# A change to a kernel

A Trainium2 kernel in raw Bass. Each change is traced through the code before it is run; then its result is given, and at the end why.

## The inputs

From the reference program:

~~~python
kernel_name = 'mk_cond_resid_d4_seqx_r8_5b4a4c'
~~~

The reference program's inputs, by name, type and shape:

~~~text
x: float32 [8, 128, 512]
itok_B_0_15: int32 [8]
itok_B_0_7: int32 [8]
itok_B_0_4: int32 [8]
itok_B_2_6: int32 [8]
L0_cond_weight: float32 [16, 512, 512]
L1_cond_W: float32 [512, 512]
L1_cond_Wr: float32 [8, 512]
L1_cond_A: float32 [8, 16, 512]
L1_cond_B: float32 [8, 512, 16]
L2_cond_weight: float32 [512, 512]
L2_cond_bias: float32 [512]
L2_cond_lora_A: float32 [5, 512, 32]
L2_cond_lora_B: float32 [512, 32]
L3_cond_W_gate: float32 [1376, 512]
L3_cond_W_up: float32 [1376, 512]
L3_cond_W_down: float32 [512, 1376]
L3_cond_A_gate: float32 [1, 16, 16, 512]
L3_cond_B_gate: float32 [1, 16, 1376, 16]
L3_cond_A_up: float32 [1, 16, 16, 512]
L3_cond_B_up: float32 [1, 16, 1376, 16]
L3_cond_A_down: float32 [1, 16, 16, 1376]
L3_cond_B_down: float32 [1, 16, 512, 16]
~~~

## The kernel

This version passes the check below. Parts that the changes do not touch are left out, as marked.

~~~python
from contextlib import ExitStack
import concourse.bass as bass
from concourse import mybir
F32 = mybir.dt.float32
F32R = mybir.dt.float32r
I32 = mybir.dt.int32
U32 = mybir.dt.uint32
ALU = mybir.AluOpType
ACT = mybir.ActivationFunctionType
P = 128
B, S, D = 8, 128, 512
C = D // P
T = B * S
H = 2
HB = B // H
HT = T // H
# ... lines 17 to 21 left out
FC = 11
LANG_BIAS = 5.0
SCALING1 = 2.0
SCALING = 0.5
BANK = 512
KC = C - 1
# ... lines 28 to 33 stand in the diff
                              wgu, agu, sel, bgu, wd, ad, bd, out):
    ctx = ExitStack()
    with ctx:
        base = (nc.sbuf_base + 31) // 32 * 32
        def at(name, off, shape, dt=F32):
            return nc.alloc_sbuf_tensor_at(name, [P, *shape], dt, offset=base + off)
        KB = 1024
        o_xf, o_xb, o_act = 0, 16 * KB, 48 * KB
        o_xa = o_act
        o_w0 = o_act + 32 * KB
# ... lines 44 to 46 left out
        o_raw = o_wgu + 16 * KB
        o_slot2 = o_raw + 16 * KB
        o_bst = o_slot2 + 8 * KB
        o_tp = o_bst + 8 * KB
        o_ad = o_tp + 8 * KB
# ... lines 52 to 76 left out
        t3_sel = at("t3_sel", o_act + 68 * KB, [2, 2, P])
        t3_st = at("t3_st", o_tp, [2, T], F32R)
        bgu_raw = [at(f"bgu_raw{i}", off, [2, B // 2, 2, P]) for i, off in enumerate([o_slot2, o_act + 44 * KB])]
        bgu_st = [at(f"bgu_st{i}", o_bst + i * 4 * KB, [B // 2, 2, P], F32R) for i in range(2)]
        wgu_raw = [at(f"wgu_raw{i}", o_raw + i * 4 * KB, [C, 2, P]) for i in range(4)]
        xt = [at(f"xt{i}", o_xa + i * 8 * KB, [2, 2, HT], F32R) for i in range(3)]
        tx = [at(f"tx{i}", o_act + (52 + 4 * i) * KB, [HB, 2, S]) for i in range(4)]
        s_tmp = at("s_tmp", o_ad + 6 * KB, [4, 2, P])
        part = [[at(f"part{g}_{k}", o_act + (72 + 8 * g + 2 * k) * KB, [HT]) for k in range(4)] for g in range(2)]
# ... lines 86 to 115 stand in the diff
            for k in shape:
                n *= k
            t = at(name, m[0], shape, dt)
            m[0] += (n + 31) // 32 * 32
# ... lines 120 to 124 left out
        bias_sb = own("bias_sb", [C])
        lo_rows16 = own("lo_rows16", [1])
        lang_i = own("lang_i", [B], I32)
        lang_f = own("lang_f", [B])
# ... lines 129 to 138 stand in the diff
        lang_bias = own("lang_bias", [B, E])
        logits = own("logits", [HB, E])
        top_v = own("top_v", [HB, 8])
        top_i = own("top_i", [HB, 8], U32)
# ... lines 143 to 148 left out
        bank = [ctx.enter_context(nc.psum_tensor(f"bank{i}", [P, BANK], F32)) for i in range(8)]
        def sem(name):
            return ctx.enter_context(nc.semaphore(name))
# ... lines 152 to 161 left out
        wd_in = [sem(f"wd_in{o}") for o in range(C)]
# ... lines 163 to 171 left out
        main_done = sem("main_done")
        p1_done, p5_done, p6_done, p7_done = sem("p1_done"), sem("p5_done"), sem("p6_done"), sem("p7_done")
        c11_ready, c12_ready, c21_ready, c22_ready = (sem(n) for n in (
            "c11_ready", "c12_ready", "c21_ready", "c22_ready"))
# ... lines 176 to 185 stand in the diff
        x_hi, t2_hi, t3_copied, t3_hi = sem("x_hi"), sem("t2_hi"), sem("t3_copied"), sem("t3_hi")
        t3_sel_step = sem("t3_sel_step")
        sel_copied, t2_uv_hi, td_copied = sem("sel_copied"), sem("t2_uv_hi"), sem("td_copied")
        bgu_hi, silu_done = sem("bgu_hi"), sem("silu_done")
# ... lines 190 to 194 left out
        hg_lo, x_sum, x_lo = sem("hg_lo"), sem("x_sum"), sem("x_lo")
        t2_lo, t3_lo = sem("t2_lo"), sem("t3_lo")
        t2_uv_lo, hi_lo_copied = sem("t2_uv_lo"), sem("hi_lo_copied")
        bgu_ready, act_mul = sem("bgu_ready"), sem("act_mul")
        bd_ready, td_lo, x3_sum = sem("bd_ready"), sem("td_lo"), sem("x3_sum")
# ... lines 200 to 207 left out
        def by_batch(tokens):
            return tokens.rearrange("p (b s) -> p b s", s=S)
        def x_f_tokens(o, cols):
            return x_f[:, cols.start // S:cols.stop // S, o]
# ... lines 212 to 228 left out
        def t3_block(h, g, par):
            rows = slice(64 * par, 64 * par + 64)
            dst = t3_st[rows, g, h * HT:(h + 1) * HT].rearrange("p (q b s) -> p q b s", b=2, s=S)
            src = t3_bank(h, g)[rows, 0:2 * S].rearrange("p (q s) -> p q s", s=S)
            return dst[:, :, par], src
        def t3_bank(h, g):
            return bank[((7, 6), (3, 7))[h][g]]
        def td_block(h, par):
            rows = slice(64 * par, 64 * par + 64)
            dst = td_st[rows, h * HT:(h + 1) * HT].rearrange("p (q b s) -> p q b s", b=2, s=S)
# ... lines 239 to 251 stand in the diff
                    (b[1, 0][0], b21_hl[:, 0], b21_hl[:, 1]),
                    (b[0, 0][0], t1_hi[:], b[0, 0][1]),
                    (t2_f[:], t2_hi_r[:], t2_lo_r[:]),
                    (b[1, 1][0], b22_hi[:], b[1, 1][1]),
                    (b[0, 1][0], t3_hi_r[:], b[0, 1][1]),
                    (b[1, 0][0], t4_hi[:], b[1, 0][1]))[k]
        def weights_of(k):
            a = {(d, i): (pair_wd(wd_raw, d, i), pair_wd(wd_lo, d, i)) for d in range(2) for i in range(2)}
            return ((a[0, 0][0], a11_hi[:], a11_lo[:]),
                    (a[0, 1][0], a12_hl[:, 0], a12_hl[:, 1]),
                    (s1_f[:], s1_hi[:], s1_lo[:]),
                    (a[0, 0][0], s2_hi[:], a[0, 0][1]),
                    (a[0, 1][0], s4_hi[:], a[0, 1][1]),
# ... lines 265 to 271 stand in the diff
            return (n // 2 * 2 + 1, n % 2), (n // 2 * 2 + 2, n % 2)
        F_ORDER = [*range(1, FC), 0]
        def raw_slot(fc):
            return F_ORDER.index(fc) % 4
        def raw_uses(fc):
            return F_ORDER.index(fc) // 4 + 1
        def wgu_block(n, i, first, end):
            fc, g = rows_of(n)[i]
            return wgu_raw[raw_slot(fc)][:, first:end, g]
# ... lines 281 to 288 left out
        def bgu_count(n, i):
            return 2 * n + i + 1
# ... lines 291 to 294 left out
        def wc_views(n, part_of):
            w = wc[1 - n % 2]
            if part_of == 0:
                src, rows = wgu_block(n, 0, 0, C).rearrange("p (k c) m -> p k c m", k=2), slice(A11, A12 + 1)
            elif part_of == 1:
                src, rows = s_tmp[:], slice(S1, S4 + 1)
            else:
                src, rows = wgu_block(n, 1, 2, C).unsqueeze(1), slice(A22, A22 + 1)
# ... lines 303 to 310 left out
        def _(sp):
# ... lines 312 to 318 left out
            for c in range(C):
                sp.dma_start(w0_raw[0][:, c], w0[adapter0[0]][:, c * D:(c + 1) * D]).then_inc(w0c_in[c], 16)
            for b in range(1, B):
                adapter = adapter0[b]
                if b >= 2:
                    sp.dma_start(x_f[:, b], xT[b]).then_inc(x_in[b], 16)
                if b == W0_RING:
                    sp.wait_ge(l0_tm, 1)
                if b > W0_RING:
                    sp.wait_ge(w0_raw_used, b - W0_RING)
                    sp.wait_ge(w0_lo, KC * (b - W0_RING))
                for k, (first, end) in enumerate(((0, 2), (2, 3), (3, 4))):
                    sp.dma_start(w0_raw[b % W0_RING][:, first:end],
                                 w0[adapter][:, first * D:end * D]).then_inc(w0_in[b % W0_RING][k], 16)
                if b == 2:
                    sp.dma_start(aw1_raw[:], aw1).then_inc(aw1_in, 16)
                    sp.dma_start(lang_i[:], ids1.partition_broadcast(P)).then_inc(lang_in, 16)
            for o in range(C):
                sp.dma_start(w1_raw[:, o], w1[:, o]).then_inc(w1_in[o], 16)
            sp.dma_start(b1_raw[:], b1).then_inc(b1_in, 16)
            adapter2 = ids_of(ids2, a2.shape[0] - 1)
            adapter3 = ids_of(ids3, agu.shape[0] - 1)
            sp.wait_ge(w0_raw_used, 6)
            sp.wait_ge(w0_lo, KC * 6)
            sp.dma_start(w2_raw[:], w2).then_inc(w2_in, 16)
            for b in range(B):
                sp.dma_start(a2_raw[:, b], a2[adapter2[b]]).then_inc(a2_in, 16)
            sp.dma_start(b2_raw[:], b2).then_inc(b2_in, 16)
            sp.dma_start(bias_sb[:], bias2).then_inc(bias_in, 16)
            sp.wait_ge(l0_tm, 8)
            sp.wait_ge(l0_tr, 8)
            sp.dma_start(sel_raw[:], sel).then_inc(sel_in, 16)
            for b in range(B):
                sp.dma_start(agu_raw[:, b], agu[adapter3[b]]).then_inc(agu_in, 16)
            def load_wgu(fc):
                sp.dma_start(wgu_raw[raw_slot(fc)][:], wgu[fc]).then_inc(wgu_in[raw_slot(fc)], 16)
            def load_bgu(p):
                raw, landed = bgu_raw[bgu_place(p)], bgu_in[bgu_place(p)]
                for b in range(B):
# ... lines 358 to 362 left out
                    else:
                        sp.dma_start(raw[rows, 0, b // 2], bgu[adapter3[b], 0]).then_inc(landed, 16)
            sp.wait_ge(w12_lo, nth["w2_3"])
# ... lines 366 to 370 left out
            sp.wait_ge(l2_tm, 2)
            for b in range(B):
                sp.dma_start(ad_raw[:, b], ad[adapter3[b]]).then_inc(ad_in, 16)
            sp.wait_ge(main_done, 16)
            load_bgu(1)
            for p in range(1, PAIRS + 1):
                sp.wait_ge(bgu_ready, bgu_count(2 * p - 1, 1))
                if p > 1:
                    load_bgu(p)
                if p < PAIRS:
# ... lines 381 to 397 stand in the diff
        def _(pool):
            pool.memset(ident[:], 0.0).then_inc(const_step, 1)
            pool.wait_ge(const_step, 1)
            pool.affine_select(out=ident[:], in_=ident[:], compare_op=ALU.not_equal, fill=1.0, base=0,
                               pattern=[[-1, P]], channel_multiplier=1).then_inc(ident_ready, 1)
            pool.iota(iota_e[:], [[1, E]], base=0, channel_multiplier=0,
# ... lines 404 to 410 left out
            for g in range(2):
                for j in range(HB):
                    rows = slice(32 * j, 32 * j + 32)
                    first = 64 * (j % 2)
# ... lines 415 to 419 left out
            for j in range(HB):
                rows = slice(32 * j, 32 * j + 32)
                first = 64 * (j % 2)
# ... lines 423 to 428 left out
            def form_s(n):
                for fc, _ in rows_of(n):
                    pool.wait_ge(wgu_in[raw_slot(fc)], 16 * raw_uses(fc))
                if n == 0:
                    pool.wait_ge(l2_tm, H)
                else:
                    pool.wait_ge(wc_lo, 3 * n - 1)
                (a11, a12), (a21, a22) = ((wgu_block(n, i, 0, 2), wgu_block(n, i, 2, C)) for i in range(2))
                pool.tensor_tensor(s_tmp[:, 0], a21, a22, ALU.add).then_inc(s_formed, 1)
                pool.tensor_tensor(s_tmp[:, 2], a11, a21, ALU.subtract).then_inc(s_formed, 1)
                pool.wait_ge(s_formed, 4 * n + 1)
                pool.tensor_tensor(s_tmp[:, 1], s_tmp[:, 0], a11, ALU.subtract).then_inc(s_formed, 1)
                pool.wait_ge(s_formed, 4 * n + 3)
                pool.tensor_tensor(s_tmp[:, 3], a12, s_tmp[:, 1], ALU.subtract).then_inc(s_formed, 1)
            for n in range(STEPS):
                form_s(n)
# ... lines 445 to 475 stand in the diff
                return act.activation(dst, src, ACT.Copy)
            def split_hi(name):
                s, n = split_source[name]
                act.wait_ge(s, n)
                raw, hi, _ = split_views(name)
                high(hi, raw).then_inc(w12_hi, 1)
            def copy_y0(b):
# ... lines 483 to 485 left out
                act.activation(y0[b % 2][:], bank[b % 2][:], ACT.Copy).then_inc(y0_copied, 1)
            def x1_high(b):
                cols = slice(b * S, (b + 1) * S)
                act.wait_ge(x1_sum, b + 1)
                high(xb[:, 0, :, cols], x_f[:, b]).then_inc(x1_hi, 1)
            def x0_high(b):
                act.wait_ge(x_in[b], 16)
                high(xa[:, 0, 1:C, b * S:(b + 1) * S], x_f[:, b, 1:C]).then_inc(x0_hi, 1)
            for b in range(2):
                act.dma_start(x_f[:, b], xT[b]).then_inc(x_in[b], 16)
            for b in range(1, B):
# ... lines 497 to 499 left out
                for k in range(KC):
# ... lines 501 to 503 left out
                    high(w0_hl[b % W0_RING][:, 0, k], w0_raw[b % W0_RING][:, 1 + k]).then_inc(w0_hi, 1)
# ... lines 505 to 517 left out
            def hg_high(h):
                act.wait_ge(l1_tr, h + 1)
                high(hg_hl[:, 0, h * HT:(h + 1) * HT], bank[0][:]).then_inc(hg_hi, 1)
            def x_high(l, h, o):
# ... lines 522 to 525 left out
                high(by_batch(dst), x_f_tokens(o, cols)).then_inc(x_hi, 1)
# ... lines 527 to 538 left out
            def t2_uv_high(h):
                act.wait_ge(l2_tm, h + 1)
                high(uv[0:2 * R2, h * HT:(h + 1) * HT], bank[h][0:2 * R2]).then_inc(t2_uv_hi, 1)
            def t2_high(h):
                act.wait_ge(t2_done, h + 1)
                high(t2_st[:, h * HT:(h + 1) * HT], bank[2 + h][:]).then_inc(t2_hi, 1)
            def wc_high(n, part_of):
                src, hi, _ = wc_views(n, part_of)
                if part_of == 0:
                    if n >= 2:
                        act.wait_ge(c21_ready, n - 1)
                    for fc, _ in rows_of(n):
                        act.wait_ge(wgu_in[raw_slot(fc)], 16 * raw_uses(fc))
                elif part_of == 1:
                    act.wait_ge(s_formed, 4 * (n + 1))
                high(hi, src).then_inc(wc_hi, 1)
            def bgu_high(n, i):
# ... lines 556 to 561 left out
                high(st, raw).then_inc(bgu_hi, 1)
            def xt_high(k):
# ... lines 564 to 566 left out
                high(xt_views(k)[0], tx[k][:]).then_inc(xt_hi, 1)
            t2_uv_high(0)
            act.wait_ge(sel_in, 16)
            high(sel_r[:], sel_raw[:, 0:3 * P].rearrange("p (g m) -> p g m", g=3)).then_inc(sel_copied, 1)
# ... lines 571 to 583 left out
            def t3_copy(h):
                act.wait_ge(l3_tm, h + 1)
                high(t3_sb[:, h], bank[3][:, h * S:(h + 1) * S]).then_inc(t3_copied, 1)
            def t3_high(h):
                act.wait_ge(t3_done, h + 1)
                act.wait_ge(t3_zeroed, 1)
                for g, par in T3_BLOCKS:
                    dst, src = t3_block(h, g, par)
                    high(dst, src).then_inc(t3_hi, 1)
            def copy_part(n, k):
# ... lines 594 to 597 left out
                high(part[n % 2][k][:], bank[4 * (n % 2) + b][:]).then_inc(part_copied[n % 2], 1)
            def silu(p, k):
                i, h = c_place(k)
                fc = rows_of(2 * p)[i][0]
                act.wait_ge(c_added, 8 * p + k + 1)
                act.activation(act_f[:, fc, h * HT:(h + 1) * HT], part[0][C_PART[k]][:], ACT.Silu).then_inc(silu_done, 1)
            def tokens_high(k):
                src, hi, _ = tokens_of(k)
                if k == 0:
                    act.wait_ge(c22_ready, STEPS - 1)
                    act.wait_ge(act_mul, 4 * PAIRS)
                elif k == 1:
                    act.wait_ge(c12_ready, STEPS)
                elif k < 4:
                    act.wait_ge(dt_formed, k - 1)
# ... lines 613 to 655 stand in the diff
            def td_high(h):
                act.wait_ge(td_done, h + 1)
                act.wait_ge(td_zeroed, 1)
                for par in range(2):
                    dst, src = td_block(h, par)
                    high(dst, src).then_inc(td_hi, 1)
# ... lines 662 to 690 left out
            for n in range(2, STEPS):
                p, g = divmod(n, 2)
                more = n + 1 < STEPS
# ... lines 694 to 709 left out
                if not more:
                    silu(p, 0)
                elif g == 0:
                    for k in (0, 1):
                        silu(p, k)
                copy_part(n, 3)
                if more:
                    for i in range(2):
# ... lines 718 to 750 stand in the diff
            def low(dst, src, hi):
                return dve.tensor_tensor(dst, src, hi.bitcast(F32), ALU.subtract)
            def split_lo(name):
                raw, hi, lo = split_views(name)
                dve.wait_ge(w12_hi, nth[name])
                if name == "b2":
                    low(hi[64:P], raw[64:P], hi[64:P]).then_inc(w12_lo, 1)
                else:
                    low(lo, raw, hi).then_inc(w12_lo, 1)
            def x1_add(b):
                dve.wait_ge(l0_tr, b + 1)
                dve.tensor_tensor(x_f[:, b], bank[2 + b % 2][:].rearrange("p (c t) -> p c t", c=C),
                                  x_f[:, b], ALU.add).then_inc(x1_sum, 1)
            def x1_low(b):
                cols = slice(b * S, (b + 1) * S)
                dve.wait_ge(x1_hi, b + 1)
                low(xb[:, 1, :, cols], x_f[:, b], xb[:, 0, :, cols]).then_inc(x1_lo, 1)
# ... lines 768 to 785 left out
            def x0_low(b):
                cols = slice(b * S, (b + 1) * S)
                dve.wait_ge(x0_hi, b)
                low(xa[:, 1, 1:C, cols], x_f[:, b, 1:C], xa[:, 0, 1:C, cols]).then_inc(x0_lo, 1)
# ... lines 790 to 897 left out
            def wc_low(n, part_of):
                src, hi, lo = wc_views(n, part_of)
                dve.wait_ge(wc_hi, 3 * n + part_of + 1)
                low(lo, src, hi).then_inc(wc_lo, 1)
            def bgu_low(n, i):
                raw, st = bgu_views(n, i)
                dve.wait_ge(bgu_hi, bgu_count(n, i))
                low_rows(st, raw).then_inc(bgu_ready, 1)
# ... lines 906 to 920 left out
            def xt_low(k):
                hi, lo = xt_views(k)
                dve.wait_ge(xt_hi, k + 1)
                low(lo, tx[k][:], hi).then_inc(xt_lo, 1)
# ... lines 925 to 945 left out
            def t3_low(h):
                if h == 0:
                    dve.wait_ge(hi_lo_copied, 1)
                for i, (g, par) in enumerate(T3_BLOCKS):
                    dst, src = t3_block(h, g, par)
                    dve.wait_ge(t3_hi, 4 * h + i + 1)
                    dve.scalar_tensor_tensor(out=dst, in0=dst.bitcast(F32),
                                             scalar=hi_lo[64 * par:64 * par + 64, 0:1],
                                             in1=src, op0=ALU.mult, op1=ALU.add).then_inc(t3_lo, 1)
            def add_c(n, k):
# ... lines 956 to 959 left out
                dve.tensor_tensor(dst[:], bank[4 * (n % 2) + b][:], dst[:], ALU.add).then_inc(c_added, 1)
            def act_product(p, k):
# ... lines 962 to 964 left out
                dve.wait_ge(c_added, 8 * p + 4 + k + 1)
                dve.tensor_tensor(dst, part[1][C_PART[k]][:], dst, ALU.mult).then_inc(act_mul, 1)
            def odd_product(h):
                dst = act_f[:, 0, h * HT:(h + 1) * HT]
                dve.wait_ge(silu_done, 4 * PAIRS + h + 1)
                dve.wait_ge(c_added, 8 * PAIRS + 2 + h + 1)
                dve.tensor_tensor(dst, part[0][C_PART[2 + h]][:], dst, ALU.mult).then_inc(act_mul, 1)
            def form_down_t(k):
# ... lines 973 to 1019 stand in the diff
            def td_low(h):
                dve.wait_ge(td_hi, 2 * h + 2)
                for par in range(2):
# ... lines 1023 to 1034 stand in the diff
            t3_low(0)
            bgu_low(0, 1)
            for part_of in (1, 2):
                wc_low(1, part_of)
# ... lines 1039 to 1055 left out
            for n in range(2, STEPS):
                p, g = divmod(n, 2)
                more = n + 1 < STEPS
# ... lines 1059 to 1070 left out
                    act_product(p, 0)
                if more:
                    for part_of in (1, 2):
                        wc_low(n + 1, part_of)
# ... lines 1075 to 1080 stand in the diff
                    for i in range(2):
                        bgu_low(n + 1, i)
# ... lines 1083 to 1116 stand in the diff
                for k, src in enumerate(srcs):
                    ins = pe.transpose(dst[:, k * P:(k + 1) * P], src, ident[:])
                return ins
            def transpose_y0(b):
# ... lines 1121 to 1123 left out
                transposes(bank[2 + b % 2], [y0[b % 2][:, c * P:(c + 1) * P] for c in range(C)]).then_inc(l0_tr, 1)
# ... lines 1125 to 1172 left out
            def base(l, h, o):
# ... lines 1174 to 1250 left out
            def lora3(dst, n, i, h):
                g = rows_of(n)[i][1]
                for q in range(2):
                    pair = 2 * h + q
                    ins = pe.matmul(dst[:, q * 2 * S:(q + 1) * 2 * S], bgu_views(n, i)[1][:, pair],
                                    t3_st[:, g, pair * 2 * S:(pair + 1) * 2 * S], start=False, stop=(q == 1),
                                    skip_group_check=True)
# ... lines 1258 to 1263 left out
            def product(dst, n, a, x, start, stop):
                w = wc[1 - n % 2]
                for c in range(2):
                    hi, lo = w[:, 0, a, c], w[:, 1, a, c]
# ... lines 1268 to 1304 left out
            def p3(n):
                _, _, y, _ = banks_of(n)
                pe.wait_ge(part_copied[n % 2], parts(n, 1))
                if n == 0:
                    pe.wait_ge(x_lo, x_splits(2, 1, C - 1))
# ... lines 1310 to 1321 left out
            def p4(n):
                _, _, _, z = banks_of(n)
                pe.wait_ge(wc_lo, 3 * n + 3)
# ... lines 1325 to 1327 left out
            def lora_z_x(n):
                x, _, _, z = banks_of(n)
                pe.wait_ge(bgu_ready, bgu_count(n, 1))
                lora3(z, n, 1, 0).then_inc(c21_ready, 1)
# ... lines 1332 to 1371 left out
            def down_ranks(i):
                fc = F_ORDER[i]
                for h in range(H):
                    pe.wait_ge(act_mul, 2 * i + h + 1 if i == FC - 1 else 2 * (FC - 1))
# ... lines 1376 to 1405 stand in the diff
                    pair_cols = slice(first, first + 2 * S)
                    dst = down_bank(i)[:, first - cols.start:first - cols.start + 2 * S]
                    ins = pe.matmul(dst, bd_st[:, first // (2 * S), o * P:(o + 1) * P],
                                    td_st[:, pair_cols], start=False, stop=(pair_cols.stop == cols.stop),
                                    skip_group_check=True)
                ins.then_inc(down_done, 1)
            def spread_ranks(h):
                pe.wait_ge(td_copied, h + 1)
                for q in range(2):
                    ins = pe.matmul(bank[2 + h][:, q * S:(q + 1) * S], td_sel[:, q], td_sb[:, h], start=True,
                                    stop=True)
                ins.then_inc(td_done, 1)
            pe.wait_ge(ad_in, 16 * B)
            pe.wait_ge(td_banks_zeroed, H)
# ... lines 1420 to 1457 stand in the diff
    from concourse import mybir as mb
    from concourse.bass_utils import run_bass_kernel_spmd as run
    a = {k: np.asarray(v) for k, v in inputs.items()}
    def chunked(w):
        *lead, k, n = w.shape
        return np.moveaxis(w.reshape(*lead, k // P, P, n), -3, -2)
    def padded(w, axis):
        shape = list(w.shape)
        shape[axis] = FC * P
# ... lines 1467 to 1512 left out
~~~

## The check

Each version is built for the chip and then run in the instruction-level simulator with its race detector on. The run must end, and the outputs must be finite and agree with the reference within bounds. A version can fail by a data race, a semaphore race, a deadlock, NaN or inf, wrong values, a read of memory that it has not written, or a refusal by the build. The simulator fills memory that was never written with NaN and refuses most reads of bytes that still belong to an earlier tile.

## Change 1, to the kernel above

~~~diff
--- before.py
+++ after.py
@@ -28,6 +28,8 @@
 WARM_UP = 9
 W0_RING = 3
 PAIRS = FC // 2
+PLAIN = 3
+DPAIRS = (FC - PLAIN) // 2
 STEPS = 2 * PAIRS + 1
 A11, A12, A22, S1, S2, S3, S4 = range(7)
 def bass_four_residual_layers(nc, xT, ids0, ids1, ids2, ids3, w0, w1, aw1, b1, w2, a2, b2, bias2,
@@ -86,30 +88,31 @@
         act_f = at("act_f", o_act + 24 * KB, [FC, T])
         ad_raw = at("ad_raw", o_ad, [B, FC, R])
         td_st = at("td_st", o_act + 68 * KB, [T], F32R)
-        td_sb = at("td_sb", o_slot2 + 7 * KB, [H, S])
+        td_sb = at("td_sb", o_xb + 30 * KB, [H, S])
         bd_raw = at("bd_raw", o_tp, [B // 2, D])
         bd_st = at("bd_st", o_bst, [B // 2, D], F32R)
-        wd_raw = at("wd_raw", o_raw + KB, [C, FC, P])
-        wd_lo = at("wd_lo", o_raw + KB, [C, FC, P], F32R)
+        wd_raw = at("wd_raw", o_raw - 2 * KB, [C, FC, P])
+        wd_lo = at("wd_lo", o_raw - 2 * KB, [C, FC, P], F32R)
         act_lo = at("act_lo", o_act + 24 * KB, [FC, T], F32R)
-        b11_hl = at("b11_hl", o_act + 85 * KB, [2, PAIRS, HT], F32R)
-        a11_hi = at("a11_hi", o_act + 80 * KB, [2, PAIRS, P], F32R)
-        b21_hl = at("b21_hl", o_xb, [2, PAIRS, HT], F32R)
-        a12_hl = at("a12_hl", o_xb + 20 * KB, [2, 2, PAIRS, P], F32R)
-        t1_hi = at("t1_hi", o_xb + 30 * KB, [PAIRS, HT], F32R)
-        t2_f = at("t2_f", o_xb + 40 * KB, [PAIRS, HT])
-        t2_lo_r = at("t2_lo_r", o_xb + 40 * KB, [PAIRS, HT], F32R)
-        odd_hi = [at(f"odd_hi{h}", o_xb + (50 + 4 * h) * KB, [HT], F32R) for h in range(H)]
-        wd0_hi = at("wd0_hi", o_xb + 52 * KB, [C, P], F32R)
-        s1_f = at("s1_f", o_ad + 5 * KB + KB // 2, [2, PAIRS, P])
-        s1_lo = at("s1_lo", o_ad + 5 * KB + KB // 2, [2, PAIRS, P], F32R)
-        s1_hi = at("s1_hi", o_ad, [2, PAIRS, P], F32R)
-        b22_hi = at("b22_hi", o_act + 88 * KB, [PAIRS, HT], F32R)
-        s2_hi = at("s2_hi", o_act + 98 * KB, [2, PAIRS, P], F32R)
-        t3_hi_r = at("t3_hi_r", o_xb, [PAIRS, HT], F32R)
-        t4_hi = at("t4_hi", o_xb + 10 * KB, [PAIRS, HT], F32R)
-        s4_hi = at("s4_hi", o_xb + 20 * KB, [2, PAIRS, P], F32R)
-        s3_hi = at("s3_hi", o_xb + 25 * KB, [2, PAIRS, P], F32R)
+        a11_hi = at("a11_hi", o_act + 80 * KB, [2, DPAIRS, P], F32R)
+        b11_hl = at("b11_hl", o_act + 84 * KB, [2, DPAIRS, HT], F32R)
+        a11_lo = at("a11_lo", o_slot2 + 4 * KB, [2, DPAIRS, P], F32R)
+        b21_hl = at("b21_hl", o_xb, [2, DPAIRS, HT], F32R)
+        a12_hl = at("a12_hl", o_xb + 16 * KB, [2, 2, DPAIRS, P], F32R)
+        plain_hi = [at(f"plain_hi{h}", o_xb + (24 + 24 * h) * KB, [PLAIN, HT], F32R) for h in range(H)]
+        t1_hi = at("t1_hi", o_xb + 32 * KB, [DPAIRS, HT], F32R)
+        t2_f = at("t2_f", o_xb + 40 * KB, [DPAIRS, HT])
+        t2_lo_r = at("t2_lo_r", o_xb + 40 * KB, [DPAIRS, HT], F32R)
+        s1_f = at("s1_f", o_ad + 6 * KB, [2, DPAIRS, P])
+        s1_lo = at("s1_lo", o_ad + 6 * KB, [2, DPAIRS, P], F32R)
+        s1_hi = at("s1_hi", o_ad, [2, DPAIRS, P], F32R)
+        s2_hi = at("s2_hi", o_act + 80 * KB, [2, DPAIRS, P], F32R)
+        b22_hi = at("b22_hi", o_act + 84 * KB, [DPAIRS, HT], F32R)
+        t3_hi_r = at("t3_hi_r", o_act + 92 * KB, [DPAIRS, HT], F32R)
+        t4_hi = at("t4_hi", o_xb, [DPAIRS, HT], F32R)
+        s4_hi = at("s4_hi", o_xb + 8 * KB, [2, DPAIRS, P], F32R)
+        s3_hi = at("s3_hi", o_xb + 12 * KB, [2, DPAIRS, P], F32R)
+        a22_hi = at("a22_hi", o_xb + 16 * KB, [2, DPAIRS, P], F32R)
         m = [o_misc]
         def own(name, shape, dt=F32):
             n = 4
@@ -129,10 +132,8 @@
         iota_e = own("iota_e", [E])
         td_sel = own("td_sel", [2, P])
         w1_raw = at("w1_raw", m[0], [C, C, P])
-        a11_lo = at("a11_lo", m[0], [2, PAIRS, P], F32R)
-        a22_hi = at("a22_hi", m[0], [2, PAIRS, P], F32R)
-        t2_hi_r = at("t2_hi_r", m[0] + 5 * KB, [PAIRS, HT], F32R)
-        assert base + m[0] + 15 * KB <= nc.sbuf_usable_end
+        wdp_hi = at("wdp_hi", m[0], [C, PLAIN, P], F32R)
+        t2_hi_r = at("t2_hi_r", m[0] + 6 * KB, [DPAIRS, HT], F32R)
         wc = [at("wc_up", o_wgu, [2, 7, 2, P], F32R), own("wc_gate", [2, 7, 2, P], F32R)]
         assert base + m[0] <= nc.sbuf_usable_end, (base + m[0], nc.sbuf_usable_end)
         m[0] = o_wgu + 15 * KB
@@ -176,10 +177,12 @@
         part_copied, c_added = [sem("gate_part_copied"), sem("up_part_copied")], sem("c_added")
         xt_formed, xt_hi, xt_lo = sem("xt_formed"), sem("xt_hi"), sem("xt_lo")
         s_formed, wc_hi, wc_lo = sem("s_formed"), sem("wc_hi"), sem("wc_lo")
-        dn_hi, dn_lo, dw_hi, dw_lo = sem("dn_hi"), sem("dn_lo"), sem("dw_hi"), sem("dw_lo")
-        d0_hi, d0_lo = sem("d0_hi"), sem("d0_lo")
+        tokens_hi, weights_hi, tokens_lo, weights_lo = (sem(name) for name in (
+            "tokens_hi", "weights_hi", "tokens_lo", "weights_lo"))
+        plain_act_hi, plain_wd_hi = sem("plain_act_hi"), sem("plain_wd_hi")
+        plain_act_lo, plain_wd_lo = sem("plain_act_lo"), sem("plain_wd_lo")
         dt_formed, ds_formed = sem("dt_formed"), sem("ds_formed")
-        dp_done, sum_copied, x_pre = sem("dp_done"), sem("sum_copied"), sem("x_pre")
+        dp_done, sum_copied, x_pre, x_banked = sem("dp_done"), sem("sum_copied"), sem("x_pre"), sem("x_banked")
         td_tm, td_done, down_done = sem("td_tm"), sem("td_done"), sem("down_done")
         w0_hi, y0_copied, x1_hi = sem("w0_hi"), sem("y0_copied"), sem("x1_hi")
         w12_hi, gap_exp, hg_hi = sem("w12_hi"), sem("gap_exp"), sem("hg_hi")
@@ -239,13 +242,14 @@
             src = bank[2 + h][rows, 0:2 * S].rearrange("p (q s) -> p q s", s=S)
             return dst[:, :, par], src
         DOWN_PIECES = [(o, slice(h * HT, (h + 1) * HT)) for h in range(H) for o in range(C)]
-        PRE_ORDER = (0, 1, 6, 7, 4, 5, 2, 3)
+        FINAL_ORDER = (0, 1, 4, 5, 6, 7, 2, 3)
+        TOKENS_HIGH, WEIGHTS_HIGH = (0, 1, 2, 4, 3, 6, 5), (0, 1, 2, 3, 5, 6, 4)
         def down_bank(i):
             return bank[((0, 4), (2, 6))[i // C][i % C // 2] + i % 2]
         def pair_act(tile, i, h):
-            return tile[:, 1:FC, h * HT:(h + 1) * HT].rearrange("p (k i) t -> p k i t", i=2)[:, :, i]
+            return tile[:, PLAIN:FC, h * HT:(h + 1) * HT].rearrange("p (k i) t -> p k i t", i=2)[:, :, i]
         def pair_wd(tile, d, i):
-            return tile[:, 2 * d:2 * d + 2, 1:FC].rearrange("p o (k i) n -> p o k i n", i=2)[:, :, :, i]
+            return tile[:, 2 * d:2 * d + 2, PLAIN:FC].rearrange("p o (k i) n -> p o k i n", i=2)[:, :, :, i]
         def tokens_of(k):
             b = {(i, h): (pair_act(act_f, i, h), pair_act(act_lo, i, h)) for i in range(2) for h in range(H)}
             return ((b[0, 0][0], b11_hl[:, 0], b11_hl[:, 1]),
@@ -265,7 +269,7 @@
                     (a[1, 0][0], s3_hi[:], a[1, 0][1]),
                     (a[1, 1][0], a22_hi[:], a[1, 1][1]))[k]
         def sum_place(k):
-            return part[k // 4][k % 4]
+            return part[0][k]
         def rows_of(n):
             if n == STEPS - 1:
                 return (0, 0), (0, 1)
@@ -381,17 +385,18 @@
                     sp.wait_ge(wc_lo, 3 * 2 * p)
                     for fc in F_ORDER[2 * p + 2:2 * p + 4]:
                         load_wgu(fc)
-            sp.wait_ge(bgu_ready, bgu_count(STEPS - 1, 1))
             sp.wait_ge(wc_lo, 3 * STEPS)
             for o in range(C):
+                if o == C - 1:
+                    sp.wait_ge(bgu_ready, bgu_count(STEPS - 1, 1))
                 sp.dma_start(wd_raw[:, o], wd[o]).then_inc(wd_in[o], 16)
             sp.wait_ge(c22_ready, STEPS)
             for b in range(B):
                 rows = slice(64 * (b % 2), 64 * (b % 2) + 64)
                 sp.dma_start(bd_raw[rows, b // 2], bd[adapter3[b]]).then_inc(bd_in, 16)
-            for i in (0, 1, 2, 3, 4, 5, 6, 7):
+            for n, i in enumerate(FINAL_ORDER):
                 o, cols = DOWN_PIECES[i]
-                sp.wait_ge(x3_sum, i + 1)
+                sp.wait_ge(x3_sum, n + 1)
                 sp.dma_start(out[o, :, cols].rearrange("p (b s) -> p b s", s=S), x_f_tokens(o, cols)).then_inc(out_sent, 16)
             sp.wait_ge(out_sent, 16 * len(DOWN_PIECES))
         @block.gpsimd
@@ -445,31 +450,6 @@
                 if n == 2:
                     pool.wait_ge(t3_done, H)
                     pool.memset(td_st[:].bitcast(F32), 0.0).then_inc(td_zeroed, 1)
-            def down_sum(k, dst, a, b, op):
-                if k > 0:
-                    pool.wait_ge(ds_formed, PAIRS * k)
-                for p in range(PAIRS):
-                    pool.tensor_tensor(dst[:, :, p], a[:, :, p], b[:, :, p], op).then_inc(ds_formed, 1)
-            def x_add_pre(n):
-                o, cols = DOWN_PIECES[PRE_ORDER[n]]
-                pool.wait_ge(sum_copied, n + 1)
-                for q in range(2):
-                    dst = x_f_tokens(o, slice(cols.start + q * 2 * S, cols.start + (q + 1) * 2 * S))
-                    pool.tensor_tensor(dst, by_batch(sum_place(n)[:, q * 2 * S:(q + 1) * 2 * S]), dst,
-                                       ALU.add).then_inc(x_pre, 1)
-            a11, a12 = (pair_wd(wd_raw, 0, i) for i in range(2))
-            a21, a22 = (pair_wd(wd_raw, 1, i) for i in range(2))
-            for o in range(C):
-                pool.wait_ge(wd_in[o], 16)
-            pool.wait_ge(wc_lo, 3 * STEPS)
-            down_sum(0, s1_f, a21, a22, ALU.add)
-            down_sum(1, a21, a11, a21, ALU.subtract)
-            pool.wait_ge(dw_lo, 1)
-            down_sum(2, a11, s1_f, a11, ALU.subtract)
-            pool.wait_ge(dw_lo, 2)
-            down_sum(3, a12, a12, a11, ALU.subtract)
-            for n in range(len(PRE_ORDER)):
-                x_add_pre(n)
         @block.scalar
         def _(act):
             def high(dst, src):
@@ -613,43 +593,53 @@
                     act.wait_ge(c21_ready, STEPS)
                 elif k == 4:
                     act.wait_ge(dp_done, 1)
+                elif k == 5:
+                    act.wait_ge(dt_formed, 4)
+                    act.wait_ge(dp_done, 1)
                 else:
-                    act.wait_ge(dt_formed, 4 if k == 5 else 3)
+                    act.wait_ge(dt_formed, 3)
                     act.wait_ge(dp_done, 2)
-                high(hi, src).then_inc(dn_hi, 1)
+                high(hi, src).then_inc(tokens_hi, 1)
             def weights_high(k):
                 src, hi, _ = weights_of(k)
                 if k == 0:
-                    for o in range(C):
+                    for o in range(2):
                         act.wait_ge(wd_in[o], 16)
                 elif k == 2:
-                    act.wait_ge(ds_formed, PAIRS)
+                    act.wait_ge(ds_formed, 1)
                     act.wait_ge(td_tm, H)
                 elif k == 3:
-                    act.wait_ge(ds_formed, 3 * PAIRS)
+                    act.wait_ge(ds_formed, 3)
                     act.wait_ge(dp_done, 1)
                 elif k == 4:
-                    act.wait_ge(ds_formed, 4 * PAIRS)
+                    act.wait_ge(ds_formed, 4)
                     act.wait_ge(dp_done, 2)
                 elif k == 5:
-                    act.wait_ge(ds_formed, 2 * PAIRS)
+                    act.wait_ge(ds_formed, 2)
                     act.wait_ge(dp_done, 2)
                 elif k == 6:
-                    act.wait_ge(dp_done, 1)
-                high(hi, src).then_inc(dw_hi, 1)
-            def odd_act_high(h):
-                if h == 0:
-                    act.wait_ge(c21_ready, STEPS)
+                    act.wait_ge(dp_done, 2)
+                high(hi, src).then_inc(weights_hi, 1)
+            def plain_act_high(h):
                 act.wait_ge(act_mul, 4 * PAIRS + h + 1)
-                high(odd_hi[h][:], act_f[:, 0, h * HT:(h + 1) * HT]).then_inc(d0_hi, 1)
-            def odd_wd_high():
-                high(wd0_hi[:], wd_raw[:, :, 0]).then_inc(d0_hi, 1)
+                high(plain_hi[h][:], act_f[:, 0:PLAIN, h * HT:(h + 1) * HT]).then_inc(plain_act_hi, 1)
+            def plain_wd_high():
+                act.wait_ge(c21_ready, STEPS)
+                for o in range(C):
+                    act.wait_ge(wd_in[o], 16)
+                high(wdp_hi[:], wd_raw[:, :, 0:PLAIN]).then_inc(plain_wd_hi, 1)
+            def bank_x(i):
+                if i < 2:
+                    act.wait_ge(c_added, 4 * STEPS)
+                else:
+                    act.wait_ge(td_copied, H)
+                o, cols = DOWN_PIECES[i]
+                high(by_batch(down_bank(i)[:]), x_f_tokens(o, cols)).then_inc(x_banked, 1)
             def copy_sum(k):
-                act.wait_ge(dp_done, (1, 3, 4, 6)[k // 2])
+                act.wait_ge(dp_done, (1, 6)[k // 2])
                 if k == 0:
                     act.wait_ge(act_mul, 2 * FC)
-                src = bank[(6, 2, 6, 6)[k // 2] + k % 2]
-                high(sum_place(k)[:], src[:]).then_inc(sum_copied, 1)
+                high(sum_place(k)[:], bank[6 + k % 2][:]).then_inc(sum_copied, 1)
             def td_copy(h):
                 act.wait_ge(td_tm, h + 1)
                 high(td_sb[:, h], bank[4 + h][:, 0:S]).then_inc(td_copied, 1)
@@ -718,33 +708,33 @@
                         bgu_high(n + 1, i)
             silu(PAIRS, 1)
             tokens_high(1)
+            plain_wd_high()
             weights_high(1)
+            plain_act_high(0)
             for h in range(H):
                 td_copy(h)
-            odd_act_high(0)
-            odd_wd_high()
+            plain_act_high(1)
+            for i in range(2):
+                bank_x(i)
             weights_high(2)
             for k in range(2):
                 copy_sum(k)
+            for i in range(2, C):
+                bank_x(i)
             tokens_high(2)
+            tokens_high(4)
+            tokens_high(3)
             for h in range(H):
                 td_high(h)
+            weights_high(3)
             act.wait_ge(bd_in, 16 * B)
             high(bd_st[:], bd_raw[:]).then_inc(bd_hi, 1)
-            tokens_high(3)
-            weights_high(3)
-            tokens_high(4)
+            weights_high(5)
+            weights_high(6)
+            tokens_high(6)
             weights_high(4)
+            tokens_high(5)
             for k in range(2, 4):
-                copy_sum(k)
-            tokens_high(5)
-            weights_high(5)
-            tokens_high(6)
-            for k in range(4, 6):
-                copy_sum(k)
-            weights_high(6)
-            odd_act_high(1)
-            for k in range(6, 8):
                 copy_sum(k)
         @block.vector
         def _(dve):
@@ -973,47 +963,67 @@
                 b11, b12, b21, b22 = (pair_act(act_f, i, h) for i in range(2) for h in range(H))
                 if k == 0:
                     dve.wait_ge(td_tm, H)
-                    dve.wait_ge(dn_lo, 1)
+                    dve.wait_ge(tokens_lo, 1)
                     ins = dve.tensor_tensor(b11, b12, b11, ALU.subtract)
                 elif k == 1:
                     dve.wait_ge(c21_ready, STEPS)
                     dve.wait_ge(dt_formed, 1)
                     ins = dve.tensor_tensor(t2_f[:], b22, b11, ALU.subtract)
                 elif k == 2:
-                    dve.wait_ge(dn_lo, 2)
+                    dve.wait_ge(tokens_lo, 2)
                     dve.wait_ge(dt_formed, 2)
                     ins = dve.tensor_tensor(b21, b21, t2_f[:], ALU.subtract)
                 else:
                     dve.wait_ge(dt_formed, 3)
                     ins = dve.tensor_tensor(b12, b22, b12, ALU.subtract)
                 ins.then_inc(dt_formed, 1)
+            def form_down_s(k):
+                (a11, a12), (a21, a22) = ((pair_wd(wd_raw, d, i) for i in range(2)) for d in range(2))
+                if k == 0:
+                    dve.wait_ge(wc_lo, 3 * STEPS)
+                    for o in range(C):
+                        dve.wait_ge(wd_in[o], 16)
+                    ins = dve.tensor_tensor(s1_f[:], a21, a22, ALU.add)
+                elif k == 1:
+                    dve.wait_ge(ds_formed, 1)
+                    ins = dve.tensor_tensor(a21, a11, a21, ALU.subtract)
+                elif k == 2:
+                    dve.wait_ge(weights_lo, 1)
+                    dve.wait_ge(ds_formed, 2)
+                    ins = dve.tensor_tensor(a11, s1_f[:], a11, ALU.subtract)
+                else:
+                    dve.wait_ge(weights_lo, 2)
+                    dve.wait_ge(ds_formed, 3)
+                    ins = dve.tensor_tensor(a12, a12, a11, ALU.subtract)
+                ins.then_inc(ds_formed, 1)
             def tokens_low(k):
                 src, hi, lo = tokens_of(k)
-                dve.wait_ge(dn_hi, k + 1)
-                if k == 2:
-                    dve.wait_ge(dt_formed, 2)
-                elif k == 3:
-                    dve.wait_ge(dt_formed, 3)
-                elif k == 4:
-                    dve.wait_ge(dt_formed, 4)
-                low(lo, src, hi).then_inc(dn_lo, 1)
+                dve.wait_ge(tokens_hi, TOKENS_HIGH.index(k) + 1)
+                if k >= 2:
+                    dve.wait_ge(dt_formed, (2, 3, 4, 4, 3)[k - 2])
+                low(lo, src, hi).then_inc(tokens_lo, 1)
             def weights_low(k):
                 src, hi, lo = weights_of(k)
-                dve.wait_ge(dw_hi, k + 1)
+                dve.wait_ge(weights_hi, WEIGHTS_HIGH.index(k) + 1)
                 if k == 0:
-                    dve.wait_ge(c21_ready, STEPS)
-                elif k == 2:
-                    dve.wait_ge(ds_formed, 3 * PAIRS)
-                elif k == 3:
-                    dve.wait_ge(ds_formed, 4 * PAIRS)
-                low(lo, src, hi).then_inc(dw_lo, 1)
-            def odd_act_low(h):
+                    dve.wait_ge(bgu_ready, bgu_count(STEPS - 1, 1))
+                elif k >= 2:
+                    dve.wait_ge(ds_formed, (3, 4, 4, 2, 1)[k - 2])
+                low(lo, src, hi).then_inc(weights_lo, 1)
+            def plain_act_low(h):
                 dve.wait_ge(td_tm, H)
-                dve.wait_ge(d0_hi, 1 + 2 * h)
-                low(act_lo[:, 0, h * HT:(h + 1) * HT], act_f[:, 0, h * HT:(h + 1) * HT], odd_hi[h][:]).then_inc(d0_lo, 1)
-            def odd_wd_low():
-                dve.wait_ge(d0_hi, 2)
-                low(wd_lo[:, :, 0], wd_raw[:, :, 0], wd0_hi[:]).then_inc(d0_lo, 1)
+                dve.wait_ge(plain_act_hi, h + 1)
+                cols = slice(h * HT, (h + 1) * HT)
+                low(act_lo[:, 0:PLAIN, cols], act_f[:, 0:PLAIN, cols], plain_hi[h][:]).then_inc(plain_act_lo, 1)
+            def plain_wd_low():
+                dve.wait_ge(plain_wd_hi, 1)
+                low(wd_lo[:, :, 0:PLAIN], wd_raw[:, :, 0:PLAIN], wdp_hi[:]).then_inc(plain_wd_lo, 1)
+            def x_add_sum(n):
+                i = (6, 7, 4, 5)[n]
+                o, cols = DOWN_PIECES[i]
+                dst = x_f_tokens(o, cols)
+                dve.wait_ge(dp_done, 3 + n // 2)
+                dve.tensor_tensor(dst, by_batch(bank[(2, 6)[n // 2] + n % 2][:]), dst, ALU.add).then_inc(x_pre, 1)
             def zero_td_bank(h):
                 dve.wait_ge(c_added, 8 * PAIRS)
                 dve.memset(bank[4 + h][:, 0:S], 0.0).then_inc(td_banks_zeroed, 1)
@@ -1023,12 +1033,18 @@
                     dst, src = td_block(h, par)
                     dve.scalar_tensor_tensor(out=dst, in0=dst.bitcast(F32), scalar=hi_lo[64 * par:64 * par + 64, 0:1],
                                              in1=src, op0=ALU.mult, op1=ALU.add).then_inc(td_lo, 1)
-            def x3_add(i):
+            def x3_add(n):
+                i = FINAL_ORDER[n]
                 o, cols = DOWN_PIECES[i]
                 dst = x_f_tokens(o, cols)
-                dve.wait_ge(x_pre, 2 * PRE_ORDER.index(i) + 2)
-                dve.wait_ge(down_done, i + 1)
-                dve.tensor_tensor(dst, by_batch(down_bank(i)[:]), dst, ALU.add).then_inc(x3_sum, 1)
+                dve.wait_ge(down_done, n + 1)
+                if i < C:
+                    dve.wait_ge(sum_copied, i + 1)
+                    other = by_batch(sum_place(i)[:])
+                else:
+                    dve.wait_ge(x_pre, 4)
+                    other = dst
+                dve.tensor_tensor(dst, by_batch(down_bank(i)[:]), other, ALU.add).then_inc(x3_sum, 1)
             xt_low(1)
             form_t(2)
             form_t(3)
@@ -1075,6 +1091,9 @@
                 else:
                     tokens_low(0)
                 add_c(n, 1)
+                if not more:
+                    weights_low(0)
+                    form_down_s(0)
                 if g == 1:
                     act_product(p, 1)
                 if more:
@@ -1083,34 +1102,38 @@
             for h in range(H):
                 add_c(STEPS - 1, 2 + h)
                 odd_product(h)
-            weights_low(0)
             tokens_low(1)
+            plain_wd_low()
+            plain_act_low(0)
             weights_low(1)
-            odd_act_low(0)
-            odd_wd_low()
             form_down_t(0)
             form_down_t(1)
+            form_down_s(1)
+            form_down_s(2)
             weights_low(2)
             tokens_low(2)
             for h in range(H):
                 td_low(h)
             form_down_t(2)
+            form_down_s(3)
+            weights_low(3)
+            tokens_low(3)
+            form_down_t(3)
+            for n in range(2):
+                x_add_sum(n)
+            weights_low(4)
+            tokens_low(4)
+            plain_act_low(1)
+            for n in range(2, 4):
+                x_add_sum(n)
             dve.wait_ge(bd_hi, 1)
             low_rows(bd_st[:], bd_raw[:]).then_inc(bd_ready, 1)
-            tokens_low(3)
-            weights_low(3)
-            form_down_t(3)
-            tokens_low(4)
-            weights_low(4)
-            for i in range(2):
-                x3_add(i)
+            weights_low(5)
             tokens_low(5)
-            weights_low(5)
+            weights_low(6)
             tokens_low(6)
-            weights_low(6)
-            odd_act_low(1)
-            for i in range(2, len(DOWN_PIECES)):
-                x3_add(i)
+            for n in range(len(FINAL_ORDER)):
+                x3_add(n)
         @block.tensor
         def _(pe):
             def transposes(dst, srcs):
@@ -1376,30 +1399,35 @@
                     for j in range(HB):
                         b = HB * h + j
                         ins = pe.matmul(bank[4 + h][32 * j:32 * j + R, 0:S], ad_raw[:, b, fc],
-                                        act_f[:, fc, b * S:(b + 1) * S], start=(i == 0), stop=(i == FC - 1))
+                                        act_f[:, fc, b * S:(b + 1) * S], start=False, stop=(i == FC - 1),
+                                        skip_group_check=True)
                     if i == FC - 1:
                         ins.then_inc(td_tm, 1)
-            def down_product(k, banks, start):
+            def down_product(k, banks, start, first=0, end=2):
                 _, t_hi, t_lo = tokens_of(k)
                 _, w_hi, w_lo = weights_of(k)
-                pe.wait_ge(dn_lo, k + 1)
-                pe.wait_ge(dw_lo, k + 1)
-                for d in range(2):
+                pe.wait_ge(tokens_lo, k + 1)
+                pe.wait_ge(weights_lo, k + 1)
+                for d in range(first, end):
                     dst = bank[banks + d]
-                    for p in range(PAIRS):
+                    for p in range(DPAIRS):
                         pe.matmul(dst[:], w_hi[:, d, p], t_hi[:, p], start=(start and p == 0), stop=False,
                                   skip_group_check=True)
                         pe.matmul(dst[:], w_hi[:, d, p], t_lo[:, p], start=False, stop=False, skip_group_check=True)
-                        ins = pe.matmul(dst[:], w_lo[:, d, p], t_hi[:, p], start=False, stop=(p == PAIRS - 1),
+                        ins = pe.matmul(dst[:], w_lo[:, d, p], t_hi[:, p], start=False, stop=(p == DPAIRS - 1),
                                         skip_group_check=True)
-                ins.then_inc(dp_done, 1)
-            def odd_chunk(i, start):
+                if end == 2:
+                    ins.then_inc(dp_done, 1)
+            def plain_chunks(i):
                 o, h = i % C, i // C
-                x_hi, x_lo = odd_hi[h][:], act_lo[:, 0, h * HT:(h + 1) * HT]
                 dst = down_bank(i)
-                pe.matmul(dst[:], wd0_hi[:, o], x_hi, start=start, stop=False, skip_group_check=True)
-                pe.matmul(dst[:], wd0_hi[:, o], x_lo, start=False, stop=False, skip_group_check=True)
-                pe.matmul(dst[:], wd_lo[:, o, 0], x_hi, start=False, stop=True, skip_group_check=True)
+                pe.wait_ge(plain_act_lo, h + 1)
+                pe.wait_ge(plain_wd_lo, 1)
+                for f in range(PLAIN):
+                    x_hi, x_lo = plain_hi[h][:, f], act_lo[:, f, h * HT:(h + 1) * HT]
+                    pe.matmul(dst[:], wdp_hi[:, o, f], x_hi, start=False, stop=False, skip_group_check=True)
+                    pe.matmul(dst[:], wdp_hi[:, o, f], x_lo, start=False, stop=False, skip_group_check=True)
+                    pe.matmul(dst[:], wd_lo[:, o, f], x_hi, start=False, stop=(f == PLAIN - 1), skip_group_check=True)
             def down_lora(i):
                 o, cols = DOWN_PIECES[i]
                 for first in range(cols.start, cols.stop, 2 * S):
@@ -1420,38 +1448,39 @@
             for i in range(FC):
                 down_ranks(i)
             down_product(0, 6, True)
+            pe.wait_ge(x_banked, 2)
+            for i in range(2):
+                plain_chunks(i)
             pe.wait_ge(td_sel_step, 1 + HB)
             pe.wait_ge(c_added, 4 * STEPS)
             for h in range(H):
                 spread_ranks(h)
-            down_product(1, 0, True)
-            pe.wait_ge(d0_lo, 2)
-            for i in range(2):
-                odd_chunk(i, False)
+            down_product(1, 0, False)
+            pe.wait_ge(x_banked, C)
             for i in range(2, C):
-                odd_chunk(i, True)
+                plain_chunks(i)
             pe.wait_ge(td_lo, 4)
             down_product(2, 2, True)
+            pe.wait_ge(sum_copied, 2)
+            down_product(3, 6, False)
+            pe.wait_ge(x_pre, 2)
+            down_product(4, 2, False)
+            for i in range(C, C + 2):
+                plain_chunks(i)
             pe.wait_ge(bd_ready, 1)
             for i in range(2):
                 down_lora(i)
-            pe.wait_ge(sum_copied, 2)
-            down_product(3, 6, False)
+            pe.wait_ge(x_pre, 4)
+            down_product(5, 6, False)
+            for i in range(C, C + 2):
+                down_lora(i)
             pe.wait_ge(sum_copied, 4)
-            down_product(4, 2, False)
-            pe.wait_ge(sum_copied, 6)
-            down_product(5, 6, False)
-            down_product(6, 4, False)
-            for i in range(2, C):
+            for i in range(C + 2, 2 * C):
+                plain_chunks(i)
                 down_lora(i)
-            pe.wait_ge(d0_lo, 3)
-            for i in range(C, C + 2):
-                odd_chunk(i, False)
-                down_lora(i)
-            pe.wait_ge(sum_copied, 8)
-            for i in range(C + 2, 2 * C):
-                odd_chunk(i, False)
-                down_lora(i)
+            for d in range(2):
+                down_product(6, 4, False, d, d + 1)
+                down_lora(2 + d)
 def kernel(**inputs):
     import numpy as np
     import concourse.bacc as bacc
~~~

### Trace

1. Inventory of the hunks, in order.
- Constants: PLAIN=3, so DPAIRS=4. Chunks 0..2 are plain and 3..10 are paired.
- Layout: wd_raw and wd_lo move to o_raw-2K, td_sb to o_xb+30K, and most of the `*_hl`, `*_hi` and `*_lo` operands move; wdp_hi is new.
- Semaphores are renamed; plain_* and x_banked are new.
- FINAL_ORDER, TOKENS_HIGH and WEIGHTS_HIGH are new; sum_place is part[0] only.
- SP: the bgu_ready wait moves to o==3, and output goes in FINAL_ORDER.
- Pool: down_sum and x_add_pre are removed.
- ACT: waits change, plain_* and bank_x are added, and the tail is reordered.
- DVE: form_down_s, x_add_sum and a new x3_add, with the tail reordered.
- PE: down_ranks uses start=False; plain_chunks is new; down_product is split by d; the order is new.

2. Does wd_raw fit? One o is 11*512 = 5.5K, so all four take 22K, from o_wgu+14K to o_wgu+36K = o_slot2+4K. wc_up is 2*7*2*128*4 = 14336 bytes, exactly 14K, so it is untouched. o=0..2 end at o_raw+14.5K, inside wgu_raw, whose readers have finished at wc_lo 33. Only o=3 enters bgu_raw0, behind `sp.wait_ge(bgu_ready, ...)`. The small tiles at `m[0] = o_wgu + 15 * KB` are also covered. The printed ones (lang_bias, logits, top_v, top_i) look like layer-1 gating; the rest of that list is left out, so a doubt stays there.

3. slot2 and o_ad. a11_lo is 4K at slot2+4K..8K, beginning where wd_raw ends. It overlays bgu_raw0, and weights_low(0) waits for the last bgu_ready. s1_f at o_ad+6..10K lies on s_tmp, free after wc_lo 33. s1_hi at o_ad 0..4K lies on ad_raw, and weights_high(2) waits `td_tm, H`.

4. o_act. a11_hi 80..84K, b11_hl 84..100K. s2_hi takes a11_hi's place, b22_hi and t3_hi_r take the halves of b11_hl; each waits dp_done≥1, which product 0 raises. part[1] (80..88K) is finished at act_mul 20, which tokens_high(0) awaits; a11_hi's own place starts at 80K as before and has shrunk.

5. o_xb. b21_hl 0..16K, a12_hl 16..24K, plain_hi0 24..30K, td_sb 30..31K, t1_hi 32..40K, t2_f 40..48K, plain_hi1 48..54K; act_f begins at 56K. No overlap. First writes follow the wait in tokens_high(1) on ACT, c12_ready 11, the wait in plain_wd_high, c21_ready 11, or the same wait in form_down_t(1).

6. wdp_hi (6K) plus t2_hi_r (8K) fill 14K at m[0], precisely wc_gate, which step 10 uses. plain_wd_high waits `c21_ready, STEPS`, and t2_hi_r is later on ACT. The p4 interior is left out, but lora_z_x shows c21 raised from step 10's second output group.

7. Indices of the reordered counters. ACT's tokens_high order is 0,1,2,4,3,6,5, equal to TOKENS_HIGH. weights_high is 0,1,2,3,5,6,4, equal to WEIGHTS_HIGH. DVE lows run 0..6, so PE's k+1 waits are right. Low of token 3 waits tokens_hi 5, of token 5 waits 7; weight 4 waits 7.

8. In-place updates. S3 overwrites a21 after ds_formed 1; S2 overwrites a11 after weights_lo 1; S4 overwrites a12 after weights_lo 2. weights_low waits (3,4,4,2,1): s1 low after S2 is formed, S2 low after S4. tokens_low waits (2,3,4,4,3): T1 low after t2, t2 low after T4, b22 low after T3. plain_act_low writes act_f chunks 0..2 only after td_tm, when the rank matmuls have read them.

9. Do start=False matmuls add to x in the banks? bank_x writes x with ACT, which does not change the written bits, says the Trainium skill's PSUM page. Banks 0,1 were last filled by step 10, whose outputs span 512 columns, so their bits are set. Banks 4,5 were last filled by step 9; a start=True in down_ranks would have cleared them, and that hunk now says start=False over the memset zeros. The bits stay set, rank sums add onto zero, and x is then added to correctly. Banks 2,3 meet start=True in spread_ranks, and product 2 starts anew afterwards.

10. Who owns the banks? bank_x(0) waits c_added 44, so add_c has read banks 0,1. bank_x(2) waits td_copied 2, also covering ACT's own read. PE waits x_banked 2, later 4. Product 2 on banks 2,3 waits td_lo 4. Product 3 on 6,7 waits sum_copied 2; product 4 on 2,3 waits x_pre 2; product 5 on 6,7 waits x_pre 4; chunks 6,7 on 6,7 wait sum_copied 4. x_add_sum(0) waits dp_done 3, x_add_sum(2) waits 4, copy_sum(2) waits 6. Every bank hand-over has a semaphore.

11. Algebra. Pieces 0,1: x+plain+M1+lora in bank, plus M0 from part[0]. Pieces 6,7: x_f gets M2, and the bank has M0+M3+M5. Pieces 4,5: x_f gets M0+M3, and the bank has M2+M4. Pieces 2,3: the bank has x+plain+M6+lora, and the part is M0+M3+M5. Is the sign of M6 the same as before? T4 and a22 are unchanged, and so is its bank. down_done comes in the order 0,1,4,5,6,7,2,3, which is FINAL_ORDER. dp_done is raised once for product 6, by `end == 2`.

12. Deadlock. DVE in step 10: after add_c(10,1), weights_low(0) and form_down_s(0) need weights_hi 1 and wd_in. All of wd needs wc_lo 33 and bgu_ready 22, both raised by DVE at n=9. weights_high(0) stands in lines not printed, before tokens_high(1); the printed ACT wait there, silu(5,1), needs c_added 42, already given. DVE's x_add_sum(0) needs product 2: tokens_lo 3, weights_lo 3, td_lo 4, all issued earlier. x_add_sum(2) needs product 3, with lows 0..3 issued before. ACT's td_high needs spread_ranks, which needs x_banked 2 and plain_act_lo 1: earlier. tokens_high(5) needs dt_formed 4, before DVE's first wait on it. copy_sum(2) needs product 5, lows 5 issued before x3_add. PE's last product needs lows 6, also before x3_add. No cycle.

13. Operands. x_add_sum and x3_add each read one PSUM tensor. form_down_s has three free dims, as weights_low has. bank_x writes fp32. The waits of the removed Pool blocks were their own, and ds_formed now counts 4.

14. Weighing. The riskiest new access is adding into x that ACT placed in banks 0, 1, 4 and 5; start=False in down_ranks together with x_banked closes it. What remains open is the unseen tiles under wd_raw's first 2K. The forecast is a pass.

Verdict before the run: it passes the check (chance of passing: 84 in 100).

### Result

The version failed with a data race.

~~~text
RaceCondition: Single-core race (core 0)
READ(wd_raw_111) without proper synchronization with prior op WRITE(wd_raw_111) which is DVE instruction #307, but this READ is only synchronized with DVE instructions through #299.
Prior Instruction I-2214 : DVE TensorTensor wait:S[ds_formed]>=3 out=[dt.float32@wd_raw_111_set+3328:[[5632, 128], [1408, 2], [256, 4], [1, 128]]] in=[dt.float32@wd_raw_111_set+3328:[[5632, 128], [1408, 2], [256, 4], [1, 128]], dt.float32@wd_raw_111_set+3200:[[5632, 128], [1408, 2], [256, 4], [1, 128]]] op=AluOpType.subtract  update:S[ds_formed]++1
Current Instruction I-1523 : ACT Activation wait:S[dp_done]>=2 out=[dt.float32r@a22_hi_133_set:[[1024, 128], [1, 1024]]] in=[dt.float32@wd_raw_111_set+3328:[[5632, 128], [1408, 2], [256, 4], [1, 128]], 0, 1, 0] func=ActivationFunctionType.Copy  update:S[weights_hi]++1
~~~

## Trying a fix

The message has ACT I-1523 (`dp_done`>=2), the `a22_hi` copy in `weights_high(6)`, reading `wd_raw` at +3328 unordered with DVE I-2214 (`ds_formed`>=3), instruction #307; the read is ordered only through #299. I-2214 is `form_down_s(3)`, which should update `a12` at 4*128 = 512. Instead it writes +3328, `a22`, and subtracts +3200, `a21`. The added unpacking line nests generators: the outer one is exhausted before either inner one runs, so both read `d` = 1, and `a11`, `a12` alias `a21`, `a22`. All four sums are wrongly addressed; waiting longer would keep wrong values. The repair must evaluate each row while its own `d` holds. Inner lists do so. `form_s` already yields eager tuples, and `form_down_t` has one flat generator, so neither shares the slip.

~~~diff
--- before.py
+++ after.py
@@ -979,5 +979,5 @@
                 ins.then_inc(dt_formed, 1)
             def form_down_s(k):
-                (a11, a12), (a21, a22) = ((pair_wd(wd_raw, d, i) for i in range(2)) for d in range(2))
+                (a11, a12), (a21, a22) = ([pair_wd(wd_raw, d, i) for i in range(2)] for d in range(2))
                 if k == 0:
                     dve.wait_ge(wc_lo, 3 * STEPS)
~~~

With inner lists, `form_down_s` writes only `s1_f`, `a21`, `a11` and `a12`; nothing alters `a22` before its own low part, which waits for the copy. The waits on `weights_lo` and `ds_formed` then guard the intended regions, and no count or address in the layout changes. What remains is a fault hidden behind this race, in the final products or additions, or in tiles on left-out lines. The printed hand-overs hold on recount, so a pass is likely. Chance of passing: 88 in 100.

The patched version passed the check.

The run confirms that list brackets cure the fault: the patched version passed, though it was not run on a chip. The patch adds no order and gives up no part of the change. One claim of the cause is false, "All four sums are wrongly addressed": `form_down_s(0)` computes `tensor_tensor(s1_f[:], a21, a22, ALU.add)`, and those three views were right. The later three sums used wrong views. No other printed line needs the same repair.

## Why change 1 failed

The deciding rule is Python's late binding: a generator looks up a variable of the enclosing generator when it runs, as the unpacking line shows. The removed Pool block was safe because it passed `d` as the constants 0 and 1. A chip would be harmed too: the engines synchronise only through semaphores, says the Trainium skill's overview. In any order, `form_down_s(1)` would compute a21 − a21.

The trace in hindsight. Step 8 went wrong. It states "S2 overwrites a11 after weights_lo 1; S4 overwrites a12 after weights_lo 2", taking the names for the views they suggest. The unpacking line that binds them was never quoted or run for d=0 and d=1. Step 11 then kept the algebra on the same assumption, and step 13 counted only the free dims of `form_down_s`.

Following S4 to d=1 would have met `weights_high(6)`, whose own wait is only `dp_done` 2. Step 14 ranked the bank accesses as riskiest and missed this new write. The patched version keeps those bank accesses and the wd_raw placement, so the doubt left open in steps 2 and 14 was no failure in the check.

To carry over. When a change rebinds operand views by nested comprehensions, evaluate the unpacking as Python does: an inner generator run after the outer one is exhausted sees the last value of the outer loop variable, so compute each view's offset before checking its waits.
